# Shared-expert down projection in `route`: the residual add moves from an identity matmul to a ScalarE pre-load of PSUM, with the hand-offs and VectorE products rearranged

A Trainium2 kernel in raw Bass, reviewed for correctness before it was run.

## The reference

~~~python
import numpy as np
import jax
import jax.numpy as jnp
def _softmax(x, axis=-1):
    return jax.nn.softmax(x, axis=axis)
def _gelu(x):
    return jax.nn.gelu(x, approximate=True)
def _silu(x):
    return jax.nn.silu(x)
def _sigmoid(x):
    return jax.nn.sigmoid(x)
def _layernorm(x, axis=-1, eps=1e-05):
    m = jnp.mean(x, axis=axis, keepdims=True)
    v = jnp.var(x, axis=axis, keepdims=True)
    return (x - m) / jnp.sqrt(v + eps)
def _scatter_add(tgt, idx, src, axis=0):
    return tgt.at[idx].add(src)
def _segment_sum(src, seg, n):
    return jax.ops.segment_sum(src, seg, n)
kernel_name = 'mk_prb_d1_jaxref_r4_9857e3'
def setup_inputs(seed: int=0):
    np.random.seed(seed)
    _w = jnp.asarray
    def _L0_attn_setup():
        import jax, jax.numpy as jnp
        import numpy as np
        import math
        DIM, NHEAD, WINDOW = (256, 16, 128)
        DK = DIM // NHEAD
        key = jax.random.key(seed)
        k1, k2, k3 = jax.random.split(key, 3)
        x = jax.random.normal(k1, (4, 512, DIM), dtype=jnp.float32)
        w_qkv = jax.random.normal(k2, (3 * DIM, DIM), dtype=jnp.float32) * (1.0 / math.sqrt(DIM))
        w_proj = jax.random.normal(k3, (DIM, DIM), dtype=jnp.float32) * (1.0 / math.sqrt(DIM))
        return {'x': x, 'w_qkv': w_qkv, 'w_proj': w_proj}
    _L0_attn_in = _L0_attn_setup()
    def _L0_ffn_setup():
        import jax, jax.numpy as jnp
        import numpy as np
        B, S, H, I, E, K = (2, 128, 256, 128, 64, 8)
        key = jax.random.key(seed)
        ks = jax.random.split(key, 8)
        return {'hidden_states': jax.random.normal(ks[0], (B, S, H), dtype=jnp.float32), 'router_w': jax.random.normal(ks[1], (H, E), dtype=jnp.float32) * 0.02, 'shared_gate_w': jax.random.normal(ks[2], (H, I), dtype=jnp.float32) * 0.02, 'shared_up_w': jax.random.normal(ks[3], (H, I), dtype=jnp.float32) * 0.02, 'shared_down_w': jax.random.normal(ks[4], (I, H), dtype=jnp.float32) * 0.02, 'expert_gate_k': jax.random.normal(ks[5], (E, H, I), dtype=jnp.float32) * 0.02, 'expert_up_k': jax.random.normal(ks[6], (E, H, I), dtype=jnp.float32) * 0.02, 'expert_down_k': jax.random.normal(ks[7], (E, I, H), dtype=jnp.float32) * 0.02}
    _L0_ffn_in = _L0_ffn_setup()
    _d = {'L0_attn_x': _L0_attn_in['x'], 'L0_attn_w_qkv': _L0_attn_in['w_qkv'], 'L0_attn_w_proj': _L0_attn_in['w_proj'], 'L0_ffn_router_w': _L0_ffn_in['router_w'], 'L0_ffn_shared_gate_w': _L0_ffn_in['shared_gate_w'], 'L0_ffn_shared_up_w': _L0_ffn_in['shared_up_w'], 'L0_ffn_shared_down_w': _L0_ffn_in['shared_down_w'], 'L0_ffn_expert_gate_k': _L0_ffn_in['expert_gate_k'], 'L0_ffn_expert_up_k': _L0_ffn_in['expert_up_k'], 'L0_ffn_expert_down_k': _L0_ffn_in['expert_down_k']}
    _x0 = _d['L0_attn_x']
    _d['L0_attn_x'] = jax.random.normal(jax.random.fold_in(jax.random.key(seed), 1), (4, 1024, 256), dtype=_x0.dtype)
    del _x0
    return _d
def reference(L0_attn_x, L0_attn_w_qkv, L0_attn_w_proj, L0_ffn_router_w, L0_ffn_shared_gate_w, L0_ffn_shared_up_w, L0_ffn_shared_down_w, L0_ffn_expert_gate_k, L0_ffn_expert_up_k, L0_ffn_expert_down_k):
    def _L0_attn_ref(x, w_qkv, w_proj):
        import jax, jax.numpy as jnp
        import numpy as np
        import math
        DIM, NHEAD, WINDOW = (256, 16, 128)
        DK = DIM // NHEAD
        B, T, C = x.shape
        qkv = jnp.einsum('btc,oc->bto', x, w_qkv)
        q, k, v = jnp.split(qkv, 3, axis=-1)
        def heads(t):
            return t.reshape(B, T, NHEAD, DK).transpose(0, 2, 1, 3)
        q, k, v = (heads(q), heads(k), heads(v))
        attn = jnp.einsum('bhqd,bhkd->bhqk', q, k) / math.sqrt(DK)
        idx = jnp.arange(T)
        mask = jnp.abs(idx[None, :] - idx[:, None]) > WINDOW
        attn = jnp.where(mask[None, None], -1000000000.0, attn)
        p = jax.nn.softmax(attn, axis=-1)
        out = jnp.einsum('bhqk,bhkd->bhqd', p, v)
        out = out.transpose(0, 2, 1, 3).reshape(B, T, C)
        return jnp.einsum('btc,oc->bto', out, w_proj)
    def _L0_ffn_ref(hidden_states, router_w, shared_gate_w, shared_up_w, shared_down_w, expert_gate_k, expert_up_k, expert_down_k):
        import jax, jax.numpy as jnp
        import numpy as np
        B, S, H, I, E, K = (2, 128, 256, 128, 64, 8)
        logits = jnp.einsum('bsh,he->bse', hidden_states.astype(jnp.float32), router_w)
        affinity = jax.nn.sigmoid(logits)
        top_scores, top_idx = jax.lax.top_k(affinity, K)
        top_w = top_scores / (jnp.sum(top_scores, axis=-1, keepdims=True) + 1e-09)
        one_hot = jax.nn.one_hot(top_idx, E, dtype=top_w.dtype)
        router_mask = jnp.einsum('bske,bsk->bse', one_hot, top_w).astype(hidden_states.dtype)
        shared = jnp.einsum('bsi,ih->bsh', jax.nn.silu(hidden_states @ shared_gate_w) * (hidden_states @ shared_up_w), shared_down_w)
        gate_out = jnp.einsum('bsh,ehi->bsei', hidden_states, expert_gate_k)
        up_out = jnp.einsum('bsh,ehi->bsei', hidden_states, expert_up_k)
        expert_act = jax.nn.silu(gate_out) * up_out
        routed = jnp.einsum('bsei,eih->bsh', expert_act * router_mask[..., None], expert_down_k)
        return shared + routed
    x = L0_attn_x
    xn = _layernorm(x, axis=-1)
    x = x + _L0_attn_ref(xn, L0_attn_w_qkv, L0_attn_w_proj) + _L0_ffn_ref(xn, L0_ffn_router_w, L0_ffn_shared_gate_w, L0_ffn_shared_up_w, L0_ffn_shared_down_w, L0_ffn_expert_gate_k, L0_ffn_expert_up_k, L0_ffn_expert_down_k)
    return x
_drawn_inputs = setup_inputs
def setup_inputs(seed=0):
    import zlib
    import numpy as np
    out = dict(_drawn_inputs(seed))
    spreads = {}
    factors = {'L0_ffn_router_w': 8.0,
     'L0_ffn_shared_gate_w': 4.846,
     'L0_ffn_shared_up_w': 4.784,
     'L0_ffn_shared_down_w': 4.809,
     'L0_ffn_expert_gate_k': 8.0,
     'L0_ffn_expert_up_k': 8.0,
     'L0_ffn_expert_down_k': 8.0}
    for name, (base, spread) in spreads.items():
        noise = np.random.default_rng([zlib.crc32(name.encode()), seed]).standard_normal(out[name].shape)
        drawn = base * np.exp(spread * noise) if base else spread * noise
        out[name] = jnp.asarray(drawn.astype(out[name].dtype))
    for name, factor in factors.items():
        out[name] = (out[name] * factor).astype(out[name].dtype)
    return out
~~~

## The kernel before

This version passed the check below.

Parts that the change does not touch are left out, as marked.

~~~python
from contextlib import ExitStack
from itertools import count
import numpy as np
import concourse.bass as bass
from concourse import mybir
F32 = mybir.dt.float32
BF16 = mybir.dt.bfloat16
F16 = mybir.dt.float16
I32 = mybir.dt.int32
ALU = mybir.AluOpType
ACT = mybir.ActivationFunctionType
AX = mybir.AxisListType
P = 128
B, T, D = 4, 1024, 256
NTOK = B * T
NTILE = NTOK // P
NH, DK = 16, 16
TT = T // P
NE, K, I = 64, 8, 128
EPS = 1e-5
MAGIC = float(0x5F3759DF)
NEG = -1.0e30
CH = 512
NCH = NTOK // CH
TPC = CH // P
NSPLIT = 3
NQK, NROWS = 3, 3
Q_RUNS, K_RUNS = ((0, 2, 0), (2, 1, 0), (3, 1, 0), (4, 2, 1)), ((0, 2, 0), (2, 2, 1), (4, 1, 0), (5, 1, 0))
KS = 6 * DK
KM = KS + 2
NU = B * NH
HG = 4
NG = NU // HG
NQ = 2
NB_ROUTED = (NTOK * K) // P + NE
W_COL = D
ROW = D + NE
WCOLS = 2 * 2 * I + D
XR = 16
WR = 8
YR = 4
MB = 3
HIGH = NTOK // 2 - 1
MINE = float(1 << 20)
IOTA = 6 * P + 2 * MB
VALUE = IOTA + NB_ROUTED
NCONST = VALUE + NTILE
E_F, AT_F, LOAD_F = range(3)
NFIELD = 3
NEW_BIT, PLACE_BIT = 7, 8
PACK, PACK_BITS = 4, 6
WORD = (1 << (PACK * PACK_BITS)) - 1
NUMBER = count()
# ... lines 54 to 61 left out
def project(nc, ctx, x, w_qk, w_vr, w_exp, c_f32, keep):
# ... lines 63 to 66 left out
    def sb(name, shape, dt=F32):
        return ctx.enter_context(nc.sbuf_tensor(name, shape, dt))
    def sem(name):
        return ctx.enter_context(nc.semaphore(name))
# ... lines 71 to 83 left out
    XT, QK, VR, CNT = 0, 2, 5, 7
# ... lines 85 to 105 left out
    with nc.Block() as block:
        @block.sync
        def _(sp):
# ... lines 109 to 115 left out
            for c in range(1, NCH):
                load(c)
            sp.dma_start(w_sh[:, :], w_exp[NE, :, :]).then_inc(shared_in, 16)
            for c in range(NCH):
                for o in range(2 if c == NCH - 1 else 4):
# ... lines 121 to 126 left out
        def _(act):
            def copy_xT(c):
                act.wait_ge(turned, c + 1)
                nc.scalar.copy(xT_all[:, :, c * CH:(c + 1) * CH], keep["psum"][:, XT:XT + 2, :]).then_inc(xT_ready, 1)
            def take_vr(c, t):
                act.wait_ge(vr_ready, c * TPC + t + 1)
# ... lines 133 to 147 left out
            def take_mid(c, o):
                act.wait_ge(rest_ready, c * 4 + o + 1)
                nc.scalar.copy(parts[:, c % 2, o, 1, :], rest[:, (c * 4 + o) % NQK, :]).then_inc(mid_ready, 1)
            copy_xT(0)
            for c in range(NCH):
# ... lines 153 to 168 left out
            for o in (2, 3):
                act.wait_ge(lo_ready, (NCH - 1) * 4 + o + 1)
                store_part(act, NCH - 1, o)
        @block.gpsimd
# ... lines 173 to 187 left out
        def _(dve):
# ... lines 189 to 223 left out
            ROOT = 6, 4, 6, 9
# ... lines 225 to 248 left out
            def normalise(c):
# ... lines 250 to 252 left out
                for t in range(TPC):
                    at = columns(c)[0] + t
                    done = nc.vector.tensor_scalar(rows[:, c % NROWS, t, 0:D], res[:, c * TPC + t, :],
                                                   small[:, 5, at:at + 1], small[:, 9, at:at + 1],
                                                   ALU.subtract, ALU.mult)
# ... lines 258 to 299 left out
            dve.wait_ge(consts_in, 16)
            nc.vector.tensor_copy(ident[:, :], consts[:, 0:P]).then_inc(consts_ready, 1)
            nc.vector.tensor_copy(cb[:, :], consts[:, P:6 * P]).then_inc(consts_ready, 1)
            nc.vector.tensor_copy(iota[:, :], consts[:, IOTA:IOTA + NB_ROUTED])
# ... lines 304 to 306 left out
            roots(1)
            for c in range(NCH):
                if c > 0:
                    leave(c - 1, 3)
                if c + 1 < NCH:
                    normalise(c + 1)
                if c + 3 < NCH:
                    moments(c + 3)
                n = c + 2
                if n % 2 and n < NCH:
                    sums(n)
                    leave(c, 0)
# ... lines 319 to 344 left out
                else:
# ... lines 346 to 356 left out
                    share(c)
            leave(NCH - 1, 3)
            count(NCH - 1)
        @block.tensor
        def _(pe):
            def transposes(c):
                pe.wait_ge(xn_ready, c + 1)
                reach(pe, xT_ready, c)
                for t in range(TPC):
                    for h in range(2):
                        done = nc.tensor.transpose(banks[XT + h][:, t * P:(t + 1) * P],
                                                   rows[:, c % NROWS, t, h * P:(h + 1) * P], ident[:, :])
                done.then_inc(turned, 1)
            def count(c):
# ... lines 371 to 374 left out
                reach(pe, count_read, c)
                nc.tensor.matmul(banks[CNT][:, 0:TPC * NE], before, tiles(0, TPC), start=True, stop=False,
                                 skip_group_check=True)
                for t in range(1, TPC):
                    nc.tensor.matmul(banks[CNT][:, t * NE:TPC * NE], ones_b, tiles(0, TPC - t), start=False,
                                     stop=(t == TPC - 1), skip_group_check=True)
                for t in range(TPC):
                    done = nc.tensor.matmul(totals, ones_b, tiles(t, 1), start=(t == 0), stop=(t == TPC - 1),
                                            skip_group_check=True)
                done.then_inc(count_ready, 1)
            def values_affinities(c, t):
                reach(pe, vr_free, c * TPC + t - 1)
                for h in range(2):
                    done = nc.tensor.matmul(banks[VR + t % 2][:, 0:D + NE],
                                            xT_all[:, h, c * CH + t * P:c * CH + (t + 1) * P], wvr[:, h, :],
                                            start=(h == 0), stop=(h == 1))
                done.then_inc(vr_ready, 1)
            def query_key(c, o):
                n = c * 4 + o
                reach(pe, rest_ready, n - NQK + 1)
                for h in range(2):
                    done = nc.tensor.matmul(banks[QK + n % NQK][:, :], wqk[:, h, o * P:(o + 1) * P],
                                            xT_all[:, h, c * CH:(c + 1) * CH], start=(h == 0), stop=(h == 1))
                done.then_inc(qk_ready, 1)
# ... lines 399 to 401 left out
            pe.wait_ge(weights_in, 32)
            for c in range(NCH):
                pe.wait_ge(xT_ready, c + 1)
                for t in range(TPC):
# ... lines 406 to 409 left out
                query_key(c, 1)
                if c + 1 < NCH:
                    transposes(c + 1)
                query_key(c, 2)
                query_key(c, 3)
            count(NCH - 1)
def load_weights(sp, keep, w_exp, n, load):
    expert = (load & ((1 << NEW_BIT) - 1)).with_bounds(min_val=0, max_val=NE - 1)
    place = (load >> PLACE_BIT).with_bounds(min_val=0, max_val=WR - 1)
    sp.dma_start(keep["wb"][:, bass.ds(place * WCOLS, WCOLS)],
                 w_exp[bass.ds(expert, 1), :, :].rearrange("e p n -> p (e n)"),
                 cond=(load >> NEW_BIT) & 1).then_inc(keep["w_in"][n % WR], 16)
def fields(engine, table, n, at, most):
    regs = [engine.alloc_register(f"entry_{next(NUMBER)}") for k in range(n)]
    engine.load(regs, table[0:1, bass.ds(at, n)])
    return [bass.RuntimeValue.of_register_unchecked(reg, min_val=0, max_val=most) for reg in regs]
def unpack(words, k, most):
    word = words[k // PACK]
    return ((word >> (PACK_BITS * (k % PACK))) & ((1 << PACK_BITS) - 1)).with_bounds(min_val=0, max_val=most)
def route(nc, ctx, keep, w_exp):
    meta_d = keep["meta_d"]
    consts, chosen, base, slot, iota, xT_all = keep["routing"]
    meta, packed, idx8, slot_ids, banks = (keep[name] for name in ("meta", "packed", "idx8", "slot_ids", "banks"))
    ident, res, w_sh = keep["ident"], keep["res"], keep["w_sh"]
    def sb(name, shape, dt=F32):
        return ctx.enter_context(nc.sbuf_tensor(name, shape, dt))
    def sem(name):
        return ctx.enter_context(nc.semaphore(name))
    HB = 3
    hot_b = sb("hot_b", [P, HB, K, NB_ROUTED], F16)
    blk = sb("blk", [P, 4, NE])
    blk_i = sb("blk_i", [P, NE], I32)
    junk = sb("junk", [P, NE])
    top8 = sb("top8", [P, NTILE, K])
    cols = sb("cols", [P, 6, MB])
    meta_c = sb("meta_c", [P, NFIELD, MB], I32)
    place_i = sb("place_i", [P, 2, NTILE * K], I32)
    place_2 = sb("place_2", [P, 2, NTILE * K, 2], F16)
    hot_l = sb("hot_l", [P, HB, K, P], F16)
    hot_v = sb("hot_v", [P, HB, K, P], F16)
    upper = sb("upper", [P, NB_ROUTED])
    gate = sb("gate_s", [P, 2, CH])
    aT = sb("aT_s", [P, 2, CH])
    value = consts[:, VALUE:VALUE + NTILE]
    dve_r, meta_ready, meta_out, meta_in = sem("dve_r"), sem("meta_ready"), sem("meta_out"), sem("meta_in")
    lanes_ready, lanes_scaled, blocks_ready, hot_used, tokens_ready, packed_ready = (
        sem("lanes_ready"), sem("lanes_scaled"), sem("blocks_ready"), sem("hot_used"), sem("tokens_ready"),
        sem("packed_ready"))
    parts_out, rows_out, shared_in = (keep[name] for name in ("parts_out", "rows_out", "shared_in"))
    rows_stored, gu_ready, gate_ready, act_ready, y_ready, y_taken, tick = (
        sem("rows_stored"), sem("gu_ready_s"), sem("gate_ready_s"), sem("act_ready_s"),
        sem("y_ready_s"), sem("y_taken_s"), sem("route_tick"))
    G, U, Y = 2, 4, 6
    with nc.Block() as block:
        @block.sync
        def _(sp):
            for j in range(2):
                sp.wait_ge(parts_out[j], 16 * 8 * (NCH // 2))
            for j in range(NROWS):
                sp.wait_ge(rows_out[j], 16 * len(range(j, NCH, NROWS)))
            sp.sem_inc(rows_stored, 1)
            sp.wait_ge(meta_ready, 1)
            sp.dma_start(meta_d.rearrange("f (c p) -> p f c", p=P), meta_c[:, :, :],
                         allow_slow_non_contiguous=True).then_inc(meta_out, 16)
            sp.wait_ge(meta_out, 16)
            sp.dma_start(meta[:, :, :], meta_d.unsqueeze(0)).then_inc(meta_in, 16)
            sp.wait_ge(meta_in, 16)
            load = fields(sp, meta[:, LOAD_F, :], WR, 0, (WR << PLACE_BIT) - 1)
            for r in range(WR):
                load_weights(sp, keep, w_exp, r, load[r])
        @block.vector
        def _(dve):
            chain = Chain(dve, dve_r)
            def product(c):
                dve.wait_ge(gate_ready, c + 1)
                if c > 1:
                    dve.wait_ge(y_ready, (c - 1) * 2)
                nc.vector.tensor_tensor(aT[:, c % 2, :], gate[:, c % 2, :], banks[U + c % 2], ALU.mult
                                        ).then_inc(act_ready, 1)
            chain.done(nc.vector.tensor_scalar(blk_i[:, :], base[:, NCH + 1, :], float(P - 1), None, ALU.add))
            chain.wait()
            chain.done(nc.vector.tensor_scalar(blk_i[:, :], blk_i[:, :], 7, None, ALU.logical_shift_right))
            chain.wait()
            nblk, ends, some, one = (blk[:, k, :] for k in range(4))
            starts = nblk
            chain.done(nc.vector.tensor_copy(nblk, blk_i[:, :]))
            chain.done(nc.vector.memset(one, 1.0))
            chain.wait()
            chain.done(nc.vector.tensor_tensor_scan(ends, one, nblk, 0.0, ALU.mult, ALU.add))
            chain.done(nc.vector.tensor_scalar(some, nblk, 0.0, None, ALU.is_gt))
            chain.wait()
            chain.done(nc.vector.tensor_tensor(starts, ends, nblk, ALU.subtract))
            chain.wait()
            chain.done(nc.vector.tensor_scalar(starts, starts, float(P), 1.0, ALU.mult, ALU.add))
            chain.wait()
            mine = slot[:, TPC:, :]
            chain.done(nc.vector.tensor_tensor(mine, mine, starts.unsqueeze(1).to_broadcast([P, NTILE, NE]), ALU.add))
            chain.wait()
            product(0)
            for n in range(NTILE):
                chain.done(nc.vector.max(top8[:, n, :], slot[:, TPC + n, :]))
            chain.wait()
            product(1)
            chain.done(nc.vector.tensor_scalar(idx8[:, :, :], top8[:, :, :], -(MINE + 1.0), None, ALU.add))
            chain.wait()
            flat = idx8.rearrange("p n k -> p (n k)")
            chain.done(nc.vector.tensor_scalar(place_i[:, 0, :], flat, P - 1, None, ALU.bitwise_and))
            chain.done(nc.vector.tensor_scalar(place_i[:, 1, :], flat, 7, None, ALU.logical_shift_right))
            chain.wait()
            chain.done(nc.vector.tensor_copy(place_2[:, :, :, :],
                                             place_i[:, :, :].unsqueeze(3).to_broadcast([P, 2, NTILE * K, 2])))
            chain.wait()
            product(2)
            def one_hot(hot, which, n, width):
                numbers = iota[:, 0:width].rearrange("p (x two) -> p x two", two=2).unsqueeze(1)
                places = place_2[:, which, n * K:(n + 1) * K, :].unsqueeze(2)
                shape = [P, K, width // 2, 2]
                return nc.vector.tensor_tensor(hot.rearrange("p k (x two) -> p k x two", two=2),
                                               numbers.to_broadcast(shape), places.to_broadcast(shape), ALU.is_equal)
            def table():
                for c in range(MB):
                    for f, of, col in ((0, one, c), (1, some, c), (2, some, MB + c)):
                        chain.done(nc.vector.scalar_tensor_tensor(
                            junk[:, :], ends, consts[:, 6 * P + col:6 * P + col + 1], of, ALU.is_le, ALU.mult,
                            accum_out=cols[:, f, c:c + 1]))
                        chain.wait()
                chain.done(nc.vector.tensor_copy(meta_c[:, AT_F, :], cols[:, 1, :]))
                chain.done(nc.vector.tensor_scalar(cols[:, 4, :], cols[:, 0, :], float(NE), None, ALU.is_lt))
                chain.done(nc.vector.tensor_tensor(cols[:, 3, :], cols[:, 1, :], cols[:, 2, :], ALU.subtract))
                chain.wait()
                chain.done(nc.vector.memset(cols[0:1, 3, 0:1], 1.0))
# ... lines 541 to 547 left out
                                                   ALU.mult))
                chain.wait()
                chain.done(nc.vector.scalar_tensor_tensor(cols[:, 3, :], cols[:, 3, :], float(1 << NEW_BIT),
                                                          cols[:, 0, :], ALU.mult, ALU.add))
                chain.wait()
                chain.done(nc.vector.tensor_tensor(meta_c[:, LOAD_F, :], cols[:, 3, :], cols[:, 5, :], ALU.add))
                chain.wait()
                dve.sem_inc(meta_ready, 1)
            for n in range(NTILE):
                c, t = divmod(n, TPC)
                if n >= HB:
                    dve.wait_ge(lanes_scaled, n - HB + 1)
                one_hot(hot_l[:, n % HB, :, :], 0, n, P).then_inc(lanes_ready, 1)
                if n >= HB:
                    dve.wait_ge(hot_used, n - HB + 1)
                else:
                    dve.wait_ge(rows_stored, 1)
                one_hot(hot_b[:, n % HB, :, :], 1, n, NB_ROUTED).then_inc(blocks_ready, 1)
                if t == 1 and 0 < c < NCH - 2:
                    product(c + 2)
                if n == TPC - 1:
                    table()
            dve.wait_ge(tokens_ready, 1)
            nums = [banks[k][:, 0:NB_ROUTED] for k in range(2)]
            chain.done(nc.vector.tensor_scalar(upper[:, :], nums[1], 0.5, float(HIGH), ALU.is_gt, ALU.mult))
            chain.wait()
            chain.done(nc.vector.tensor_tensor(upper[:, :], upper[:, :], nums[0], ALU.add))
            chain.wait()
            chain.done(nc.vector.tensor_tensor(slot_ids[:, :], upper[:, :], nums[1], ALU.add))
            chain.wait()
        @block.gpsimd
        def _(pool):
            parts = meta[:, 0:2, :].rearrange("o f (w k) -> o f w k", k=PACK)
            pool.wait_ge(meta_in, 16)
            pool.sem_inc(tick, 1)
            nc.gpsimd.tensor_copy(packed[:, :, :], parts[:, :, :, PACK - 1]).then_inc(packed_ready, 1)
            for k in range(PACK - 2, -1, -1):
                done = 2 * (PACK - 2 - k) + 1
                pool.wait_ge(packed_ready, done)
                pool.sem_inc(tick, 1)
                nc.gpsimd.tensor_scalar(packed[:, :, :], packed[:, :, :], float(1 << PACK_BITS), None, ALU.mult
                                        ).then_inc(packed_ready, 1)
                pool.wait_ge(packed_ready, done + 1)
                pool.sem_inc(tick, 1)
                nc.gpsimd.tensor_tensor(packed[:, :, :], packed[:, :, :], parts[:, :, :, k], ALU.add
                                        ).then_inc(packed_ready, 1)
        @block.scalar
        def _(act):
            def silu(c):
                act.wait_ge(gu_ready, c + 1)
                if c > 1:
                    act.wait_ge(act_ready, c - 1)
                nc.scalar.activation(gate[:, c % 2, :], banks[G + c % 2], ACT.Silu).then_inc(gate_ready, 1)
            def take(c):
                for h in range(2):
                    n = c * TPC + 2 * h
                    act.wait_ge(y_ready, c * 2 + h + 1)
                    nc.scalar.copy(res[:, n:n + 2, :].rearrange("p n c -> p (n c)"), banks[Y + h]
                                   ).then_inc(y_taken, 1)
            def scale(n):
                act.wait_ge(lanes_ready, n + 1)
                if n >= HB:
                    act.wait_ge(hot_used, n - HB + 1)
                nc.scalar.activation(hot_v[:, n % HB, :, :], hot_l[:, n % HB, :, :], ACT.Copy, scale=value[:, n:n + 1]
                                     ).then_inc(lanes_scaled, 1)
            silu(0)
            silu(1)
            take(0)
            silu(2)
            take(1)
            for n in range(NTILE):
                c, t = divmod(n, TPC)
                scale(n)
                if t == 0 and c > 0 and c + 2 < NCH:
                    silu(c + 2)
                if t == 1 and c > 0 and c + 1 < NCH:
                    take(c + 1)
        @block.tensor
        def _(pe):
            def gate_up(c, part):
                if c > 1 and part == 0:
                    pe.wait_ge(act_ready, c - 1)
                for h in range(2):
                    w = h * 2 * I + part * I
                    last = nc.tensor.matmul(banks[(G, U)[part] + c % 2], w_sh[:, w:w + I],
                                            xT_all[:, h, c * CH:(c + 1) * CH], start=(h == 0), stop=(h == 1))
                if part == 1:
                    last.then_inc(gu_ready, 1)
            def down(c, h):
                pe.wait_ge(act_ready, c + 1)
                if c > 0:
                    pe.wait_ge(y_taken, (c - 1) * 2 + h + 1)
                for t in (2 * h, 2 * h + 1):
                    out = banks[Y + h][:, (t % 2) * D:(t % 2 + 1) * D]
                    nc.tensor.matmul(out, aT[:, c % 2, t * P:(t + 1) * P], w_sh[:, 4 * I:4 * I + D],
                                     start=True, stop=False)
                    last = nc.tensor.matmul(out, ident[:, :], res[:, c * TPC + t, :], start=False, stop=True)
                last.then_inc(y_ready, 1)
            def hots(n):
                bank = n // (NTILE // 2)
                pe.wait_ge(blocks_ready, n + 1)
                pe.wait_ge(lanes_scaled, n + 1)
                for k in range(K):
                    done = nc.tensor.matmul(banks[bank][:, 0:NB_ROUTED], hot_v[:, n % HB, k, :], hot_b[:, n % HB, k, :],
                                            start=(n % (NTILE // 2) == 0 and k == 0),
                                            stop=(n % (NTILE // 2) == NTILE // 2 - 1 and k == K - 1),
                                            skip_group_check=True)
                done.then_inc(hot_used, 1)
            pe.wait_ge(shared_in, 16)
            for part in range(2):
                gate_up(0, part)
            for part in range(2):
                gate_up(1, part)
            for h in range(2):
                down(0, h)
# ... lines 663 to 666 left out
            for n in range(NTILE):
                c, t = divmod(n, TPC)
                hots(n)
                if t < 2 and c + 3 < NCH:
                    gate_up(c + 3, t)
                if t >= 2 and c + 2 < NCH:
                    down(c + 2, t - 2)
            pe.wait_ge(hot_used, NTILE)
            pe.sem_inc(tokens_ready, 1)
LOADS = len(Q_RUNS) + len(K_RUNS)
# ... lines 677 to 685 left out
def experts(nc, ctx, keep, w_exp):
    rows_d, y_d = keep["rows_d"], keep["y_d"]
    ident, meta, packed, slot_ids, banks, wb = (
        keep[name] for name in ("ident", "meta", "packed", "slot_ids", "banks", "wb"))
    def sb(name, shape, dt=F32):
        return ctx.enter_context(nc.sbuf_tensor(name, shape, dt))
    def sem(name):
        return ctx.enter_context(nc.semaphore(name))
    def sems(name, n):
        return [sem(f"{name}{i}") for i in range(n)]
    NW = 4
# ... lines 697 to 700 left out
    gate = sb("gate", [P, 2, P])
    aT = sb("aT", [P, 2, P])
    wgu = sb("wgu", [P, NW, 2, 2 * I])
    x_in, w_in, y_out = sems("xb_in", XR), keep["w_in"], keep["y_out"]
    idx_ready = sem("idx_ready_x")
    px_ready, xT_ready, wgu_ready, g_ready, u_ready, gate_ready, act_ready = (
        sem("px_ready"), sem("xTe_ready"), sem("wgu_ready"), sem("g_ready"), sem("u_ready"), sem("gate_ready"),
        sem("act_ready"))
    y_ready, ys_ready = sem("y_ready"), sem("ys_ready")
    tick = sem("tick")
    PX, G, U, Y = 0, 2, 4, 6
    LAST = NB_ROUTED // XR - 1
# ... lines 713 to 722 left out
    with nc.Block() as block:
        @block.sync
        def _(sp):
# ... lines 726 to 729 left out
            def step(i, stacks=None):
                for r in range(XR):
# ... lines 732 to 737 left out
                    if exists(i, r + WR):
                        sp.wait_ge(y_ready, i * XR + (r + 1))
                        load_weights(sp, keep, w_exp, r, load[r % 8])
            step(0)
# ... lines 742 to 746 left out
        def _(pool):
            def step(i, q):
                if not first(i) or q > 1:
                    pool.wait_ge(ys_ready, i * (2 * XR) + (q - 1) * XR)
                    pool.sem_inc(tick, 1)
                nc.gpsimd.tensor_copy(idx_ring[:, q, :], slot_ids[:, bass.ds(i * (2 * XR) + q * XR, XR)]
                                      ).then_inc(idx_ready, 1)
                pool.wait_ge(idx_ready, i * 2 + q + 1)
                for r in range(XR):
                    if not first(i) or q > 0:
                        pool.wait_ge(ys_ready, i * (2 * XR) + (q * XR + r - XR + 1))
                        pool.sem_inc(tick, 1)
                    nc.gpsimd.indirect_dma_start(
                        out=xb[:, r, :], out_offset=None, in_=rows_d,
# ... lines 761 to 767 left out
            nc.gpsimd.memset(keep["qk"][KS:KM, :, 1, :, :], 1.0)
        @block.tensor
        def _(pe):
            def turn_x(i, r):
# ... lines 772 to 774 left out
                for h in range(2):
                    last = nc.tensor.transpose(banks[PX + r % 2][:, h * P:(h + 1) * P],
                                               xb[:, r % XR, h * P:(h + 1) * P], ident[:, :])
                last.then_inc(px_ready, 1)
            def gate_up(i, r):
                pe.wait_ge(wgu_ready, i * XR + r + 1)
                pe.wait_ge(xT_ready, i * XR + r + 1)
                if not first(i) or r > 1:
                    pe.wait_ge(act_ready, i * XR + (r - 1))
                for part, bank, ready in ((0, G, g_ready), (1, U, u_ready)):
                    for h in range(2):
                        last = nc.tensor.matmul(banks[bank + r % 2][:, 0:P],
                                                wgu[:, r % NW, h, part * I:(part + 1) * I], xT[:, r % 2, h, :],
                                                start=(h == 0), stop=(h == 1))
                    last.then_inc(ready, 1)
            def down(i, r, at):
                if not first(i) or r > 1:
                    pe.wait_ge(ys_ready, i * XR + (r - 1))
                pe.wait_ge(act_ready, i * XR + r + 1)
                nc.tensor.matmul(banks[Y + r % 2][:, 0:D], aT[:, r % 2, :], wb[:, bass.ds(at + 4 * I, D)],
                                 start=True, stop=True).then_inc(y_ready, 1)
            def step(i):
                words = fields(pe, packed[:, AT_F, :], XR // PACK, i * (XR // PACK), WORD)
# ... lines 798 to 810 left out
        def _(act):
            def copy_x(i, r):
                if not first(i) or r > 1:
                    act.wait_ge(u_ready, i * XR + (r - 1))
                act.wait_ge(px_ready, i * XR + r + 1)
                nc.scalar.copy(xT[:, r % 2, :, :].rearrange("p h q -> p (h q)"), banks[PX + r % 2][:, 0:D]
                               ).then_inc(xT_ready, 1)
            def silu(i, r):
                if not first(i) or r > 1:
                    act.wait_ge(act_ready, i * XR + (r - 1))
                act.wait_ge(g_ready, i * XR + r + 1)
                nc.scalar.activation(gate[:, r % 2, :], banks[G + r % 2][:, 0:P], ACT.Silu).then_inc(gate_ready, 1)
            def copy_w(i, r, at):
                act.wait_ge(w_in[r % WR], i * (16 * XR // WR) + 16 * (r // WR + 1))
                if not first(i) or r >= NW:
                    act.wait_ge(u_ready, i * XR + (r - NW + 1))
                nc.scalar.copy(wgu[:, r % NW, :, :].rearrange("p h c -> p (h c)"), wb[:, bass.ds(at, 4 * I)]
                        ).then_inc(wgu_ready, 1)
            def step(i):
# ... lines 830 to 851 left out
        def _(dve):
            def product(i, r):
                dve.wait_ge(gate_ready, i * XR + r + 1)
                dve.wait_ge(u_ready, i * XR + r + 1)
                if not first(i) or r > 1:
                    dve.wait_ge(y_ready, i * XR + (r - 1))
                nc.vector.tensor_tensor(aT[:, r % 2, :], gate[:, r % 2, :], banks[U + r % 2][:, 0:P], ALU.mult
                                        ).then_inc(act_ready, 1)
            def take_y(i, r, e):
                if r % 2 == 0 and (not first(i) or r >= 2 * YR):
                    dve.wait_ge(y_out[r // 2 % YR], i * (16 * XR // (2 * YR)) + 16 * (r // (2 * YR)))
                dve.wait_ge(y_ready, i * XR + r + 1)
                nc.vector.tensor_scalar(ys[:, r // 2 % YR, r % 2, :], banks[Y + r % 2][:, 0:D],
                                        xb[:, r % XR, bass.ds(e + W_COL, 1)], None, ALU.mult).then_inc(ys_ready, 1)
# ... lines 866 to 874 left out
def attend(nc, ctx, keep, onorm):
# ... lines 876 to 879 left out
    def sb(name, shape, dt=F32):
        return ctx.enter_context(nc.sbuf_tensor(name, shape, dt))
    def sem(name):
        return ctx.enter_context(nc.semaphore(name))
    def sems(name, n):
        return [sem(f"{name}{i}") for i in range(n)]
    LA = TT
    HT = TT // 2
    HTOK = HT * P
    CUT = HT + 1
# ... lines 890 to 901 left out
    RING = 3
# ... lines 903 to 920 left out
    NAHEAD = HG * TT
    PER_GROUP = NAHEAD + 4
    M_LATE, O_0, O_1, M_EARLY = range(4)
    TURN_AT = 0, 2, 3, 5
# ... lines 925 to 950 left out
    PARTS = (0, CUT), (CUT, TT)
    SUMS = {(1, 0): (0, 0), (1, 2): (0, 1), (2, 0): (0, 2), (2, 1): (0, 3), (2, 3): (0, 4),
# ... lines 953 to 966 left out
    with nc.Block() as block:
# ... lines 968 to 988 left out
        def _(pe):
# ... lines 990 to 996 left out
            def scores_q(g, q, i, hh):
                lo, hi = window(i)
                reach(pe, s1_free, ahead_entry(g, i, hh) - (RING - 1))
                nc.tensor.matmul(ring_bank(ahead_entry(like(g), i, hh))[:, 0:(hi - lo) * P], qk[0:KS, q, 0, hh, i * P:(i + 1) * P],
                                 qk[0:KS, q, 1, hh, lo * P:hi * P], start=True, stop=True).then_inc(s1_ready, 1)
            def scores_k(g, q, j, hh):
                lo, hi = window(j)
# ... lines 1004 to 1007 left out
            def values(j, part):
# ... lines 1009 to 1020 left out
                if b == hi:
                    last.then_inc(pv_done, 1)
            def turn_maxima(done, part, g, k):
                a, b = PARTS[part]
# ... lines 1025 to 1030 left out
            def turn_outputs(read, half, g, k):
# ... lines 1032 to 1034 left out
                for t in range(HT):
                    last = nc.tensor.transpose(out[:, t * P:(t + 1) * P],
                                               oT[:, (HT * half + t) * P:(HT * half + t + 1) * P], ident[:, :])
                last.then_inc(s1_ready, 1)
            def before_values(g, j):
                pe.wait_ge(p_ready, g * (HG * TT) + HG * (j + 1))
# ... lines 1041 to 1094 left out
        def _(act):
# ... lines 1096 to 1102 left out
            def copy_slots(i, h):
                reach(act, y_in[h], i * (16 * K))
                nc.scalar.copy(idx_ring[:, h, :].unsqueeze(1), idx8[:, bass.ds(i * 2 + h, 1), :]).then_inc(idx_ready, 1)
            def copy_values(g, half):
                for hh in range(HG):
                    last = nc.scalar.copy(va[:, hh, half * HT:(half + 1) * HT, 0:DK],
                                          v_sb[:, bass.ds(g * HG + hh, 1), half * HT:(half + 1) * HT, :]
                                          .rearrange("p o t d -> p (o t) d"))
                last.then_inc(va_ready, 1)
            def copy_outputs(g, half):
                act.wait_ge(pv_done, g * TT + (HT + 1, TT)[half])
                if not is_first(g):
                    act.wait_ge(s1_ready, turn_entry(g, O_0 + half) + 1)
                nc.scalar.copy(oT[:, half * HTOK:(half + 1) * HTOK], banks[OB + half]).then_inc(o_read, 1)
            def group(g):
                for j in range(TT):
# ... lines 1119 to 1225 left out
        def _(pool):
            PACE, EARLY = HG * TT // (2 * K), 2
# ... lines 1228 to 1251 left out
def merge(nc, ctx, keep, onorm, w_proj, out):
    ident, banks, res = (keep[name] for name in ("ident", "banks", "res"))
    def sb(name, shape, dt=F32):
        return ctx.enter_context(nc.sbuf_tensor(name, shape, dt))
    def sem(name):
        return ctx.enter_context(nc.semaphore(name))
# ... lines 1258 to 1262 left out
    with nc.Block() as block:
        @block.sync
        def _(sp):
            sp.dma_start(wp[:, :, :], w_proj).then_inc(wp_in, 16)
            for n in range(NTILE):
                sp.wait_ge(proj_read, n + 1)
                sp.dma_start(out[n, :, :], res[:, n, :]).then_inc(stored, 16)
            sp.wait_ge(stored, 16 * NTILE)
        @block.tensor
        def _(pe):
            def turn(n):
                if n > 1:
                    pe.wait_ge(turned_read, n - 1)
                for h in range(2):
                    last = nc.tensor.transpose(banks[n % 2][:, h * P:(h + 1) * P],
                                               heads[:, n % TT, n // TT, h * P:(h + 1) * P], ident[:, :])
                last.then_inc(turned, 1)
            turn(0)
            turn(1)
            pe.wait_ge(wp_in, 16)
            for n in range(NTILE):
# ... lines 1284 to 1288 left out
                for h in range(2):
                    last = nc.tensor.matmul(banks[2 + n % 2][:, 0:D], oT2[:, n % 2, h, :], wp[:, h, :],
                                            start=(h == 0), stop=(h == 1))
                last.then_inc(proj_ready, 1)
        @block.scalar
        def _(act):
# ... lines 1295 to 1306 left out
def build(nc, x, w_qk, w_vr, w_proj, w_exp, c_f32, out):
    with ExitStack() as ctx:
        def sb(name, shape, dt=F32):
            return ctx.enter_context(nc.sbuf_tensor(name, shape, dt))
        def dram(name, shape, dt=F32):
            return nc.dram_tensor(name, shape, dt, kind="Internal").ap()
        psum = ctx.enter_context(nc.psum_tensor("psum", [P, 8, 512], F32))
        keep = {
# ... lines 1315 to 1329 left out
            "qk_in": [[ctx.enter_context(nc.semaphore(f"qk_in{q}{half}")) for half in range(2)] for q in range(NQ)],
            "y_out": [ctx.enter_context(nc.semaphore(f"y_out{r}")) for r in range(YR)],
            "parts_out": [ctx.enter_context(nc.semaphore(f"parts_out{j}")) for j in range(2)],
            "rows_out": [ctx.enter_context(nc.semaphore(f"rows_out{j}")) for j in range(NROWS)],
            "shared_in": ctx.enter_context(nc.semaphore("shared_in")),
            "w_in": [ctx.enter_context(nc.semaphore(f"wb_in{i}")) for i in range(WR)],
        }
        big = sb("xT_all_or_onorm", [P, 2, NTOK])[:, :, :]
        with ExitStack() as routing:
            def rt(name, shape, dt=F32):
                return routing.enter_context(nc.sbuf_tensor(name, shape, dt))
# ... lines 1341 to 1370 left out
def kernel(L0_attn_x, L0_attn_w_qkv, L0_attn_w_proj, L0_ffn_router_w, L0_ffn_shared_gate_w,
# ... lines 1372 to 1392 left out
    ins = [nc.dram_tensor("in_" + k, a.shape, mybir.dt.from_np(a.dtype), kind="ExternalInput").ap()
           for k, a in arrays.items()]
    out = nc.dram_tensor("out", (NTILE, P, D), F32, kind="ExternalOutput").ap()
# ... lines 1396 to 1399 left out
~~~

## The change

The shared expert's down projection used to add the residual rows with a second fp32 matmul against `ident`, which costs TensorE time in a phase that also runs the one-hot matmuls. ScalarE now copies the residual rows of the next chunk into banks `Y` and `Y + 1` right after it has taken the previous result out. The down matmuls then accumulate onto those rows with `start=False`. `x_put` replaces `y_taken` as the hand-off to TensorE, and the first three `product` calls move later so that VectorE waits less for the gate.

~~~diff
--- before.py
+++ after.py
@@ -429,9 +429,9 @@
 def route(nc, ctx, keep, w_exp):
     meta_d = keep["meta_d"]
     consts, chosen, base, slot, iota, xT_all = keep["routing"]
     meta, packed, idx8, slot_ids, banks = (keep[name] for name in ("meta", "packed", "idx8", "slot_ids", "banks"))
-    ident, res, w_sh = keep["ident"], keep["res"], keep["w_sh"]
+    res, w_sh = keep["res"], keep["w_sh"]
     def sb(name, shape, dt=F32):
         return ctx.enter_context(nc.sbuf_tensor(name, shape, dt))
     def sem(name):
         return ctx.enter_context(nc.semaphore(name))
@@ -455,11 +455,11 @@
     lanes_ready, lanes_scaled, blocks_ready, hot_used, tokens_ready, packed_ready = (
         sem("lanes_ready"), sem("lanes_scaled"), sem("blocks_ready"), sem("hot_used"), sem("tokens_ready"),
         sem("packed_ready"))
     parts_out, rows_out, shared_in = (keep[name] for name in ("parts_out", "rows_out", "shared_in"))
-    rows_stored, gu_ready, gate_ready, act_ready, y_ready, y_taken, tick = (
+    rows_stored, gu_ready, gate_ready, act_ready, x_put, y_ready, tick = (
         sem("rows_stored"), sem("gu_ready_s"), sem("gate_ready_s"), sem("act_ready_s"),
-        sem("y_ready_s"), sem("y_taken_s"), sem("route_tick"))
+        sem("x_put"), sem("y_ready_s"), sem("route_tick"))
     G, U, Y = 2, 4, 6
     with nc.Block() as block:
         @block.sync
         def _(sp):
@@ -504,23 +504,22 @@
             chain.wait()
             mine = slot[:, TPC:, :]
             chain.done(nc.vector.tensor_tensor(mine, mine, starts.unsqueeze(1).to_broadcast([P, NTILE, NE]), ALU.add))
             chain.wait()
-            product(0)
             for n in range(NTILE):
                 chain.done(nc.vector.max(top8[:, n, :], slot[:, TPC + n, :]))
+            product(0)
             chain.wait()
-            product(1)
             chain.done(nc.vector.tensor_scalar(idx8[:, :, :], top8[:, :, :], -(MINE + 1.0), None, ALU.add))
             chain.wait()
             flat = idx8.rearrange("p n k -> p (n k)")
             chain.done(nc.vector.tensor_scalar(place_i[:, 0, :], flat, P - 1, None, ALU.bitwise_and))
             chain.done(nc.vector.tensor_scalar(place_i[:, 1, :], flat, 7, None, ALU.logical_shift_right))
             chain.wait()
             chain.done(nc.vector.tensor_copy(place_2[:, :, :, :],
                                              place_i[:, :, :].unsqueeze(3).to_broadcast([P, 2, NTILE * K, 2])))
+            product(1)
             chain.wait()
-            product(2)
             def one_hot(hot, which, n, width):
                 numbers = iota[:, 0:width].rearrange("p (x two) -> p x two", two=2).unsqueeze(1)
                 places = place_2[:, which, n * K:(n + 1) * K, :].unsqueeze(2)
                 shape = [P, K, width // 2, 2]
@@ -562,9 +561,9 @@
                     dve.wait_ge(hot_used, n - HB + 1)
                 else:
                     dve.wait_ge(rows_stored, 1)
                 one_hot(hot_b[:, n % HB, :, :], 1, n, NB_ROUTED).then_inc(blocks_ready, 1)
-                if t == 1 and 0 < c < NCH - 2:
+                if t == 1 and c < NCH - 2:
                     product(c + 2)
                 if n == TPC - 1:
                     table()
             dve.wait_ge(tokens_ready, 1)
@@ -597,20 +596,26 @@
                 act.wait_ge(gu_ready, c + 1)
                 if c > 1:
                     act.wait_ge(act_ready, c - 1)
                 nc.scalar.activation(gate[:, c % 2, :], banks[G + c % 2], ACT.Silu).then_inc(gate_ready, 1)
+            def put(c, h):
+                n = c * TPC + 2 * h
+                nc.scalar.copy(banks[Y + h], res[:, n:n + 2, :].rearrange("p n c -> p (n c)")).then_inc(x_put, 1)
             def take(c):
                 for h in range(2):
                     n = c * TPC + 2 * h
                     act.wait_ge(y_ready, c * 2 + h + 1)
-                    nc.scalar.copy(res[:, n:n + 2, :].rearrange("p n c -> p (n c)"), banks[Y + h]
-                                   ).then_inc(y_taken, 1)
+                    nc.scalar.copy(res[:, n:n + 2, :].rearrange("p n c -> p (n c)"), banks[Y + h])
+                    if c + 1 < NCH:
+                        put(c + 1, h)
             def scale(n):
                 act.wait_ge(lanes_ready, n + 1)
                 if n >= HB:
                     act.wait_ge(hot_used, n - HB + 1)
                 nc.scalar.activation(hot_v[:, n % HB, :, :], hot_l[:, n % HB, :, :], ACT.Copy, scale=value[:, n:n + 1]
                                      ).then_inc(lanes_scaled, 1)
+            for h in range(2):
+                put(0, h)
             silu(0)
             silu(1)
             take(0)
             silu(2)
@@ -634,15 +639,13 @@
                 if part == 1:
                     last.then_inc(gu_ready, 1)
             def down(c, h):
                 pe.wait_ge(act_ready, c + 1)
-                if c > 0:
-                    pe.wait_ge(y_taken, (c - 1) * 2 + h + 1)
+                pe.wait_ge(x_put, c * 2 + h + 1)
                 for t in (2 * h, 2 * h + 1):
                     out = banks[Y + h][:, (t % 2) * D:(t % 2 + 1) * D]
-                    nc.tensor.matmul(out, aT[:, c % 2, t * P:(t + 1) * P], w_sh[:, 4 * I:4 * I + D],
-                                     start=True, stop=False)
-                    last = nc.tensor.matmul(out, ident[:, :], res[:, c * TPC + t, :], start=False, stop=True)
+                    last = nc.tensor.matmul(out, aT[:, c % 2, t * P:(t + 1) * P], w_sh[:, 4 * I:4 * I + D],
+                                            start=False, stop=True, skip_group_check=True)
                 last.then_inc(y_ready, 1)
             def hots(n):
                 bank = n // (NTILE // 2)
                 pe.wait_ge(blocks_ready, n + 1)
~~~

## The check

The check is the build for the chip, then a run in the instruction-level simulator with its race detector on. The run must end, and the outputs must be finite and agree with the reference within bounds. The ways it can end:

A. it passes
B. a data race: two accesses to the same memory (SBUF, PSUM or DRAM) that nothing orders, a PSUM bank conflict among them
C. a semaphore race: a wait that different increments can meet, or an increment or clear that is not ordered with a wait and can change what the wait sees
D. deadlock or hang: instructions wait on each other for ever, whether the build finds the cycle, the simulator stops, or the run times out
E. NaN or inf turns up in an output or on the way
F. wrong values: finite, but they differ from the reference by more than the check allows
G. a read of memory that was never written or still holds another tile's data, or an access out of bounds
H. the build refuses the kernel: no space, an operand or instruction that the hardware rules do not allow, or a check of the builder such as low-precision accumulation
I. the chip stops the program with an error

## The review, before the run

**Riskiest place: what `start=False` adds to.** `put` writes banks 6 and 7 (`Y = 6`) from ScalarE. `down` then runs `start=False, stop=True, skip_group_check=True`, and no matmul in those banks has `start=True` any more in this block. The Trainium skill's PSUM page says that ScalarE writes do not change the has-written bits. A matmul without the start flag adds where the bit is set and overwrites where it is clear. A start matmul clears the bits of the whole 2 KiB bank in the quadrants it writes, then sets only its own columns. The result for chunk 0 therefore depends on what `project` left in the two banks.

- **Bank 6.** `VR = 5`, so odd `t` in `values_affinities` writes `banks[6][:, 0:D + NE]`, columns 0..319, with `start=(h == 0)`. Columns 320..511 are left clear.
- `down(0, 0)` with t=0 covers columns 0..255, where the bits are set, so tile 0 adds correctly.
- With t=1 it covers columns 256..511. Only 256..319 add. In 320..511 the product overwrites the seed, so tile 1 loses `res` in features 64..255.
- **Bank 7.** `CNT = 7`. `count` opens `banks[CNT][:, 0:TPC*NE]` with start, then opens `totals` with `start=(t == 0)`. The definition of `totals` is not shown. If it lies in the same bank, its start clears columns 0..255 again, leaving about 64 set columns.
- If `totals` lies elsewhere, columns 256..511 are still clear. Either way tile 3 loses most or all of its residual, and in the likely layout tile 2 does too.
- **Later chunks.** Chunk 0's matmuls set every column of both banks and nothing clears them again. `hots` uses banks 0 and 1, and `gate_up` uses 2 to 5. Chunks 1 to 7 therefore add properly.

`take(0)` copies these sums into `res`, which `merge` stores to `out`. Roughly 600 columns by 128 rows lack an `x` of unit variance. The values are finite, since the overwrite leaves a valid product. The old code was immune because `start=True` opened the group and the residual went through TensorE.

**Semaphore counts.** `x_put` rises in the order (0,0), (0,1), (1,0), and so on, 16 in all. `down(c, h)` waits for `c * 2 + h + 1`, which matches. `y_ready` still rises once per `down`.

**Deadlock.** `product(2)` now comes at n=1 through `c < NCH - 2`, and c = 0..5 gives products 2..7, each once. It needs `silu(2)`, which follows `take(0)`, which needs `down(0, ·)` and so `product(0)`. `take(1)` needs `down(1, ·)`, which needs `product(1)`, still before the loop. `down(2, 0)` at PE trip n=2 needs `product(2)` and put(2,0), which follows `take(1)`. No cycle.

**Races.** `put(c + 1, h)` follows `take(c, h)` on the same in-order engine and overwrites the bank just read. This write-after-read has no semaphore, but FIFO order covers it; a small doubt remains about the detector. TensorE touches the bank only after `x_put`. While ScalarE works on bank 6, `down(c, 1)` is in bank 7. `put(0, ·)` comes after the block boundary that the old `gate_up(0)` already relied on. `put(c)` reading `res` and `take(c)` writing it are ordered through `x_put` and `y_ready`. The reuse of `aT` is unchanged.

**Shapes and rules.** The copies are 512 fp32 columns, one whole bank, and ScalarE may write 4-byte data to PSUM. `ident` is no longer used in `route`, and its removal there is consistent. `skip_group_check` avoids the group check. No memory that was never written is read.

**Least trusted:** the `start=False` matmul in `down` for c = 0. No shown line sets the bits of columns 320..511 in bank 6.

A 6%, B 4%, C 1%, D 2%, E 1%, F 83%, G 1%, H 2%, I 0%

Forecast: F

## The result

The version failed with a data race.

~~~text
RaceCondition: Single-core race (core 0)
WRITE(psum) without proper synchronization with prior op READ(psum) which is Activation instruction #153, but this WRITE is only synchronized with Activation instructions through #151.
Prior Instruction I-1960 : ACT TensorCopy wait:S[y_ready_s]>=1 out=[dt.float32@res_set:[[8192, 128], [1, 512]]] in=[dt.float32@psum_set+3072:[[4096, 128], [1, 512]]] 
Current Instruction I-1961 : ACT TensorCopy out=[dt.float32@psum_set+3072:[[4096, 128], [1, 512]]] in=[dt.float32@res_set+1024:[[8192, 128], [1, 512]]]  update:S[x_put]++1
~~~

## The repair

A later version passed the same check. Against the failing version:

~~~diff
--- before.py
+++ after.py
@@ -424,19 +424,19 @@
     engine.load(regs, table[0:1, bass.ds(at, n)])
     return [bass.RuntimeValue.of_register_unchecked(reg, min_val=0, max_val=most) for reg in regs]
 def unpack(words, k, most):
     word = words[k // PACK]
     return ((word >> (PACK_BITS * (k % PACK))) & ((1 << PACK_BITS) - 1)).with_bounds(min_val=0, max_val=most)
 def route(nc, ctx, keep, w_exp):
     meta_d = keep["meta_d"]
     consts, chosen, base, slot, iota, xT_all = keep["routing"]
     meta, packed, idx8, slot_ids, banks = (keep[name] for name in ("meta", "packed", "idx8", "slot_ids", "banks"))
-    res, w_sh = keep["res"], keep["w_sh"]
+    ident, res, w_sh = keep["ident"], keep["res"], keep["w_sh"]
     def sb(name, shape, dt=F32):
         return ctx.enter_context(nc.sbuf_tensor(name, shape, dt))
     def sem(name):
         return ctx.enter_context(nc.semaphore(name))
     HB = 3
     hot_b = sb("hot_b", [P, HB, K, NB_ROUTED], F16)
     blk = sb("blk", [P, 4, NE])
     blk_i = sb("blk_i", [P, NE], I32)
     junk = sb("junk", [P, NE])
@@ -450,21 +450,21 @@
     upper = sb("upper", [P, NB_ROUTED])
     gate = sb("gate_s", [P, 2, CH])
     aT = sb("aT_s", [P, 2, CH])
     value = consts[:, VALUE:VALUE + NTILE]
     dve_r, meta_ready, meta_out, meta_in = sem("dve_r"), sem("meta_ready"), sem("meta_out"), sem("meta_in")
     lanes_ready, lanes_scaled, blocks_ready, hot_used, tokens_ready, packed_ready = (
         sem("lanes_ready"), sem("lanes_scaled"), sem("blocks_ready"), sem("hot_used"), sem("tokens_ready"),
         sem("packed_ready"))
     parts_out, rows_out, shared_in = (keep[name] for name in ("parts_out", "rows_out", "shared_in"))
-    rows_stored, gu_ready, gate_ready, act_ready, x_put, y_ready, tick = (
+    rows_stored, gu_ready, gate_ready, act_ready, x_put, y_ready, y_taken, tick = (
         sem("rows_stored"), sem("gu_ready_s"), sem("gate_ready_s"), sem("act_ready_s"),
-        sem("x_put"), sem("y_ready_s"), sem("route_tick"))
+        sem("x_put"), sem("y_ready_s"), sem("y_taken_s"), sem("route_tick"))
     G, U, Y = 2, 4, 6
     with nc.Block() as block:
         @block.sync
         def _(sp):
             for j in range(2):
                 sp.wait_ge(parts_out[j], 16 * 8 * (NCH // 2))
             for j in range(NROWS):
                 sp.wait_ge(rows_out[j], 16 * len(range(j, NCH, NROWS)))
             sp.sem_inc(rows_stored, 1)
@@ -593,34 +593,35 @@
         @block.scalar
         def _(act):
             def silu(c):
                 act.wait_ge(gu_ready, c + 1)
                 if c > 1:
                     act.wait_ge(act_ready, c - 1)
                 nc.scalar.activation(gate[:, c % 2, :], banks[G + c % 2], ACT.Silu).then_inc(gate_ready, 1)
             def put(c, h):
                 n = c * TPC + 2 * h
+                act.wait_ge(y_taken, (c - 1) * 2 + h + 1)
                 nc.scalar.copy(banks[Y + h], res[:, n:n + 2, :].rearrange("p n c -> p (n c)")).then_inc(x_put, 1)
             def take(c):
                 for h in range(2):
                     n = c * TPC + 2 * h
                     act.wait_ge(y_ready, c * 2 + h + 1)
-                    nc.scalar.copy(res[:, n:n + 2, :].rearrange("p n c -> p (n c)"), banks[Y + h])
-                    if c + 1 < NCH:
+                    nc.scalar.copy(res[:, n:n + 2, :].rearrange("p n c -> p (n c)"), banks[Y + h]
+                                   ).then_inc(y_taken, 1)
+                if c + 1 < NCH:
+                    for h in range(2):
                         put(c + 1, h)
             def scale(n):
                 act.wait_ge(lanes_ready, n + 1)
                 if n >= HB:
                     act.wait_ge(hot_used, n - HB + 1)
                 nc.scalar.activation(hot_v[:, n % HB, :, :], hot_l[:, n % HB, :, :], ACT.Copy, scale=value[:, n:n + 1]
                                      ).then_inc(lanes_scaled, 1)
-            for h in range(2):
-                put(0, h)
             silu(0)
             silu(1)
             take(0)
             silu(2)
             take(1)
             for n in range(NTILE):
                 c, t = divmod(n, TPC)
                 scale(n)
                 if t == 0 and c > 0 and c + 2 < NCH:
@@ -634,23 +635,27 @@
                     pe.wait_ge(act_ready, c - 1)
                 for h in range(2):
                     w = h * 2 * I + part * I
                     last = nc.tensor.matmul(banks[(G, U)[part] + c % 2], w_sh[:, w:w + I],
                                             xT_all[:, h, c * CH:(c + 1) * CH], start=(h == 0), stop=(h == 1))
                 if part == 1:
                     last.then_inc(gu_ready, 1)
             def down(c, h):
                 pe.wait_ge(act_ready, c + 1)
-                pe.wait_ge(x_put, c * 2 + h + 1)
+                if c > 0:
+                    pe.wait_ge(x_put, (c - 1) * 2 + h + 1)
                 for t in (2 * h, 2 * h + 1):
                     out = banks[Y + h][:, (t % 2) * D:(t % 2 + 1) * D]
                     last = nc.tensor.matmul(out, aT[:, c % 2, t * P:(t + 1) * P], w_sh[:, 4 * I:4 * I + D],
-                                            start=False, stop=True, skip_group_check=True)
+                                            start=(c == 0 and t == 2 * h), stop=(c > 0), skip_group_check=True)
+                    if c == 0:
+                        last = nc.tensor.matmul(out, ident[:, :], res[:, t, :], start=False, stop=True,
+                                                skip_group_check=True)
                 last.then_inc(y_ready, 1)
             def hots(n):
                 bank = n // (NTILE // 2)
                 pe.wait_ge(blocks_ready, n + 1)
                 pe.wait_ge(lanes_scaled, n + 1)
                 for k in range(K):
                     done = nc.tensor.matmul(banks[bank][:, 0:NB_ROUTED], hot_v[:, n % HB, k, :], hot_b[:, n % HB, k, :],
                                             start=(n % (NTILE // 2) == 0 and k == 0),
                                             stop=(n % (NTILE // 2) == NTILE // 2 - 1 and k == K - 1),
~~~

## Which parts matter

Each of these was run through the same check:

- only the part of the repair at lines 616 to 617 (from `for h in range(2):`) of the failing version: deadlocked ("DeadlockException: Deadlock detected! / simulate(): machine quiescent with 17 timeline(s) still parked — deadlock: /   core 0 I-1476: parked on SemWait { wait: SyncWait { sync_type: semaphore, id: 155, ant_name: Some("meta_ready"), wait_mode: sem_ge_imm, wait_value: Some(1), wait_reg: None }, receive_overhead_ns: 0 }")
- the repair without its part at lines 607 to 608 (from `nc.scalar.copy(res[:, n:n + 2, :].rearrange("p n c -> p (n c)"), banks`) of the failing version: deadlocked ("DeadlockException: Deadlock detected! / simulate(): machine quiescent with 16 timeline(s) still parked — deadlock: /   core 0 I-1476: parked on SemWait { wait: SyncWait { sync_type: semaphore, id: 155, ant_name: Some("meta_ready"), wait_mode: sem_ge_imm, wait_value: Some(1), wait_reg: None }, receive_overhead_ns: 0 }")
- the repair without its part at lines 616 to 617 (from `for h in range(2):`) of the failing version: was refused by the build ("ValueError: I-1954: sem-ge-imm wait on semaphore #170 (y_taken_s) compares with -1, which the hardware reads as unsigned 4294967295. A wait value must be between 0 and 2147483647. /   line 1407, in kernel: r = run_bass_kernel_spmd(nc, [{"in_" + k: a for k, a in arrays.items()}], core_ids=[0])")
- the repair without its part at lines 643 to 647 (from `pe.wait_ge(x_put, c * 2 + h + 1)`) of the failing version: deadlocked ("DeadlockException: Deadlock detected! / simulate(): machine quiescent with 17 timeline(s) still parked — deadlock: /   core 0 I-1476: parked on SemWait { wait: SyncWait { sync_type: semaphore, id: 155, ant_name: Some("meta_ready"), wait_mode: sem_ge_imm, wait_value: Some(1), wait_reg: None }, receive_overhead_ns: 0 }")
- only the part of the repair at lines 433 to 433 (from `res, w_sh = keep["res"], keep["w_sh"]`) of the failing version: failed with a data race, as before
- only the part of the repair at lines 459 to 461 (from `rows_stored, gu_ready, gate_ready, act_ready, x_put, y_ready, tick = (`) of the failing version: failed with a data race, as before

## Why

**The fault.** In the failing version `take` reads a PSUM bank, and `put`, on the same engine, overwrites that bank in the next instruction:

`nc.scalar.copy(res[:, n:n + 2, :].rearrange("p n c -> p (n c)"), banks[Y + h])` followed by `put(c + 1, h)`.

The first copy raises no semaphore and the second waits for none. The change had deleted `y_taken`, which used to release the bank to its next writer. That writer was TensorE and is now ScalarE, and nothing replaced the release.

**The message, decoded.**
- `psum_set+3072` is 6 × 512, so bank 6, that is `Y` with h = 0.
- The prior instruction waits `y_ready_s>=1`, which is `c * 2 + h + 1` for c = 0, h = 0. It writes `res` from offset 0, so it is the h = 0 copy of `take(0)`.
- The current instruction reads `res_set+1024`, which is 4 × 256, so tile 4. It raises `x_put`, so it is `put(1, 0)`.

ScalarE's order in the block is put(0,0), put(0,1), silu(0), silu(1), take(0) with h = 0, then put(1,0). If these are numbered consecutively and the take is #153, then silu(0) is #151. The wait on `y_ready` leads back through `down(0, 0)`, `act_ready`, `product(0)` and `gate_ready` to silu(0). That agrees with "only synchronized with Activation instructions through #151". The checker does not take program order on one engine as ordering here. The same pair occurs for c = 0..6 and both h; the run stopped at the first.

**What removes it.** Two lines act together: `.then_inc(y_taken, 1)` on the take's copy, and `act.wait_ge(y_taken, (c - 1) * 2 + h + 1)` in `put`. For `put(1, 0)` the wait value is 1, met when the h = 0 copy of `take(0)` completes. This is a real ordering, not a change of label.

**What the new wait forces, by the runs.**
- With the rest of the repair but with `put(0, h)` kept, the wait value is (0 − 1) × 2 + 0 + 1 = −1, and the build refuses it.
- With only `put(0, h)` removed, the run deadlocks. On TensorE, `down(0, 0)` waits for `x_put` to reach 1. On ScalarE the first remaining increment is `put(1, 0)`, placed after the h = 0 copy of `take(0)`. That copy waits for `y_ready`, which `down(0, 0)` raises.
- The repair without its `down` part closes the same cycle.
- The repair without its `take` part leaves `put(1, 0)` waiting on a `y_taken` that no line raises.

In these deadlocks `meta_ready` is only downstream. VectorE's loop reaches `product(2)` at n = 1, before `table()` at n = 3. `product(2)` needs `silu(2)`, which comes after the blocked `take(0)`.

**What is not part of the cure.** The `ident` line and the semaphore declaration are support; each alone leaves the race. Moving both puts after both takes is not needed for the ordering; no run isolates it.

The `start` flag and identity matmul for chunk 0 do not touch this race. They replace the seed that the deleted `put(0, h)` gave. They also answer a different hazard: the PSUM page of the Trainium skill says a matmul without the start flag overwrites where the written bit is clear. No run shows whether the failing version would also have given wrong values in chunk 0.

A smaller edit against this race alone would keep `put(0, h)` and add the `y_taken` increment with a wait only for c > 0 (not run). It would leave that hazard open.

## On a chip

Nothing shown settles whether this pair does harm on a chip. The Trainium skill calls ScalarE's queue strict FIFO, says back-to-back ACTIVATEs overlap by about 93 ns, and records stale reads between neighbouring VectorE instructions and of a ScalarE accumulator output used by the next op, but it gives no measurement of a ScalarE write following a ScalarE read of the same PSUM bank. The certain objection is the checker's.

## The review in hindsight

The review found the exact pair and dismissed it: "This write-after-read has no semaphore, but FIFO order covers it; a small doubt remains about the detector." It assumed that one engine's program order counts as ordering for the race detector, and left B at 4%.

The printed code argued against that assumption. In this block `chain.wait()` and `packed_ready` separate dependent instructions on one engine. Where ScalarE reuses a buffer, a wait leads back to the earlier use: `silu` reuses `gate` behind `act_ready`, and `scale` reuses `hot_v` behind `hot_used`. `put` after `take` had no such path. The diff also showed the release of these banks, `y_taken`, deleted while a new writer was added. Tracing what `y_ready >= 1` proves would have ended at silu(0), short of the take.

The forecast of F rested on the written bits in chunk 0. That argument follows the PSUM page for bank 6, and the repair does restore a start flag and an identity matmul there. The run stopped at the first take-and-put pair, so it neither confirms nor refutes it. The counts of `x_put`, and the finding of no cycle, met no contradiction.

## What to carry to other kernels

When a change moves the next writer of a buffer onto the engine that has just read it, keep the release semaphore and let the engine wait on its own increment: this race detector reported two neighbouring ScalarE instructions. For each reuse, follow the waits backwards and see whether they reach the earlier access; program order alone did not count here. When such a wait is added, work out its value for the first trip, where a formula with `c - 1` can go negative. If the first trip's producer is removed, give its consumer another source and check its wait counts again; here the two sides deadlocked without that.
